# A change to a kernel

A Trainium2 kernel in raw Bass. Each change is traced through the code before it is run; then its result is given, and at the end why.

## The inputs

From the reference program:

~~~python
kernel_name = 'mk_gnn_resnorm_d2_gnn_r32_b40e53'
~~~

The reference program's inputs, by name, type and shape:

~~~text
x: float32 [1250, 512]
src: int32 [20000]
dst: int32 [20000]
edge_attr_32: float32 [20000, 32]
edge_attr_4: float32 [20000, 4]
L0_gnn_W: float32 [512, 512]
L0_gnn_b: float32 [512]
L0_gnn_a: float32 [1024, 1]
L1_gnn_W_pre0: float32 [128, 128]
L1_gnn_b_pre0: float32 [128]
L1_gnn_W_pre1: float32 [128, 128]
L1_gnn_W_nd0: float32 [128, 128]
L1_gnn_b_nd0: float32 [128]
L1_gnn_W_nd1: float32 [128, 128]
L1_gnn_W_g1: float32 [256, 256]
L1_gnn_b_g1: float32 [256]
L1_gnn_W_g2: float32 [256, 256]
L1_gnn_b_g2: float32 [256]
L1_gnn_W_f1: float32 [32, 32]
L1_gnn_W_f2: float32 [32, 512]
L1_gnn_W_s1: float32 [384, 32]
L1_gnn_W_s2: float32 [32, 512]
L1_gnn_W_o0: float32 [128, 128]
L1_gnn_b_o0: float32 [128]
L1_gnn_W_o1: float32 [128, 128]
~~~

## The kernel

This version passes the check below. Parts that the changes do not touch are left out, as marked.

~~~python
import numpy as np
import concourse.bass as bass
from concourse import mybir
from contextlib import ExitStack
F32 = mybir.dt.float32
F32R = mybir.dt.float32r
I32 = mybir.dt.int32
ALU = mybir.AluOpType
ACT = mybir.ActivationFunctionType
AX = mybir.AxisListType
N, D, E = 1250, 512, 20000
MUL, HID, EA, SH = 128, 32, 32, 4
P = 128
NB = -(-N // P)
NPAD = NB * P
LASTN = N - (NB - 1) * P
EP = 125
EC = E // EP
GE = 2 * P
NG = (E + NB * (GE - 1)) // GE
NT = 2 * NG
ROW = EA + SH + 2
IL, JD = EA, EA + SH + 1
XT = D + 2
TC, ONE = D, D + 1
TW = D + 3 * MUL
R = 4
U = 8
assert NG % U == 0 and U % R == 0
SLOPE = 0.1
EPS = 1e-5
NS = 16
assert NS * EA == 512 and EC % (2 * NS) == 0
def build(nc, x, src, dst, edge_rows, W, b, a, W_pre0, b_pre0, W_pre1, W_nd0, b_nd0, W_nd1, W_g1, b_g1,
          W_g2, b_g2, W_f1, W_f2, W_s1, W_s2, W_o0, b_o0, W_o1, out):
    ctx = ExitStack()
    with ctx:
        def sb(name, shape, dt=F32, scope=ctx):
            return scope.enter_context(nc.sbuf_tensor(name, shape, dt))
        def sem(name):
            return ctx.enter_context(nc.semaphore(name))
        def after(eng, s_, count):
            if not (isinstance(count, int) and count <= 0):
                eng.wait_ge(s_, count)
        slots_d = nc.dram_tensor("slots_d", [P * NT, ROW], F32, kind="Internal").ap()
        f_d = nc.dram_tensor("f_d", [NG * 2 * ROW, P], F32, kind="Internal").ap()
        xt_d = nc.dram_tensor("xt_d", [NPAD, XT], F32, kind="Internal").ap()
        tab_d = nc.dram_tensor("tab_d", [NPAD, TW], F32, kind="Internal").ap()
        ident = sb("ident", [P, P])
        below = sb("below", [P, P])
        ones = sb("ones", [P, P])
        iota_i = sb("iota_i", [P, P], I32)
        iota = sb("iota", [P, P])
        half = sb("half", [P, 1])
        pcol_i = sb("pcol_i", [P, 1], I32)
        pcol = sb("pcol", [P, 1])
        epsc = sb("epsc", [P, 1])
        W_sb = sb("W_sb", [P, 4, D])
        b_bc = sb("b_bc", [P, D])
# ... lines 60 to 72 left out
        ws1 = sb("ws1", [P, 3, HID])
        ws1ab = sb("ws1ab", [P, HID])
        ws1c = sb("ws1c", [P, HID])
        w2 = sb("w2", [P, D])
        gblk = sb("gblk", [P, NG], I32)
        ring = sb("ring", [P, max(R * 2 * TW, U * 2 * XT)])
        er = ring[0:EP, 0:EC * ROW].rearrange("p (c w) -> p c w", w=ROW)
        xg = ring[:, 0:U * 2 * XT].rearrange("p (r k w) -> p r k w", r=U, k=2)
        xj = ring[:, 0:R * 2 * TW].rearrange("p (r k w) -> p r k w", r=R, k=2)
        ed = sb("ed", [P, U, 2, ROW])
        xt = sb("xt", [P, NB, D])
        s_bc = sb("s_bc", [P, NB, P])
        acc = sb("acc", [P, NB, D + 1])
        x1 = sb("x1", [P, NB, D])
        selfx = xt
        p1h = sb("p1h", [P, NB, 3 * MUL], F32R)
        p1l = sb("p1l", [P, NB, 3 * MUL], F32R)
        P0 = sb("P0", [P, NB, HID])
        sorting = ExitStack()
        a_bc = sb("a_bc", [P, 2, D], scope=sorting)
        si = sb("si", [EP, 2, EC], I32, scope=sorting)
        blk_i = sb("blk_i", [EP, EC], I32, scope=sorting)
        loc_i = sb("loc_i", [EP, EC], I32, scope=sorting)
        blk = sb("blk", [EP, EC], scope=sorting)
        oh10 = sb("oh10", [EP, NB, EC], scope=sorting)
        inc = sb("inc", [EP, NB, EC], scope=sorting)
        prev = sb("prev", [EP, NB], scope=sorting)
        rowtot = sb("rowtot", [EP, NB], scope=sorting)
        ones10 = sb("ones10", [P, NB], scope=sorting)
        ngf = sb("ngf", [P, NB], scope=sorting)
        ngi = sb("ngi", [P, NB], I32, scope=sorting)
        ngincl = sb("ngincl", [P, NB], scope=sorting)
        start = sb("start", [P, NB], scope=sorting)
        off = sb("off", [P, NB], scope=sorting)
        slot = sb("slot", [EP, EC], scope=sorting)
        slot_i = sb("slot_i", [EP, EC], I32, scope=sorting)
        slot_t = sb("slot_t", [EP, EC], I32, scope=sorting)
        slot_p = sb("slot_p", [EP, EC], I32, scope=sorting)
        rowpos = sb("rowpos", [EP, EC], I32, scope=sorting)
        cnt = sb("cnt", [P, NG], scope=sorting)
        fill = sb("fill", [P, 22, ROW], scope=sorting)
        stage = sb("stage", [EP, 2, NS, ROW], scope=sorting)
        stage_pos = sb("stage_pos", [EP, 2, NS], I32, scope=sorting)
        wa = sb("wa", [P, 4, 2], scope=sorting)
        wa_bc = sb("wa_bc", [P, 2, D], scope=sorting)
# ... lines 118 to 120 left out
        wf_diag = x1[:, 0, 0:P]
# ... lines 122 to 127 left out
        ps = ctx.enter_context(nc.psum_tensor("ps", [P, 8, 512], F32))
        consts = sem("consts")
        pool_c = sem("pool_c")
        in_e = sem("in_e")
        in_x = sem("in_x")
        in_a = sem("in_a")
        in_w = sem("in_w")
        in_er = sem("in_er")
        in_f = sem("in_f")
        wf_cleared = sem("wf_cleared")
        fill_ready = sem("fill_ready")
        filled = sem("filled")
        wa_ready = sem("wa_ready")
        wabc_ready = sem("wabc_ready")
        score_ready = sem("score_ready")
        sbc_ready = sem("sbc_ready")
        rowtot_ready = sem("rowtot_ready")
        base_ready = sem("base_ready")
        xt_ready = sem("xt_ready")
        xt_out = sem("xt_out")
        vc = sem("vc")
        vn = [0]
        def link(eng, ins):
            vn[0] += 1
            ins.then_inc(vc, 1)
            eng.wait_ge(vc, vn[0])
        with nc.Block() as block:
            @block.sync
            def _(sp):
                sp.dma_start(si[:, 0, :], src.rearrange("(p c) -> p c", p=EP)).then_inc(in_e, 16)
                sp.dma_start(si[:, 1, :], dst.rearrange("(p c) -> p c", p=EP)).then_inc(in_e, 16)
                sp.dma_start(er, edge_rows.rearrange("(p c) w -> p c w", p=EP)).then_inc(in_er, 16)
                sp.wait_ge(fill_ready, 1)
                sd = slots_d.rearrange("(p t) w -> p t w", p=P)
                for c in range(NT // 22):
                    sp.dma_start(sd[:, 22 * c:22 * c + 22, :], fill[:, :, :]).then_inc(filled, 16)
                sp.wait_ge(consts, 1)
                sp.dma_start(xt[:, 0:NB - 1, :], x[0:(NB - 1) * P, :].rearrange("(b p) n -> p b n", p=P)).then_inc(in_x, 16)
                sp.dma_start(xt[0:LASTN, NB - 1, :], x[(NB - 1) * P:N, :]).then_inc(in_x, 16)
                sp.wait_ge(filled, 16 * (NT // 22))
            @block.scalar
            def _(act):
                act.dma_start(W_sb[:, :, :], W.rearrange("(c p) n -> p c n", p=P)).then_inc(in_a, 16)
                act.dma_start(a_bc[:, :, :].rearrange("p c n -> p (c n)"), a.rearrange("n o -> (o n)").partition_broadcast(P)).then_inc(in_a, 16)
                act.dma_start(b_bc[:, :], b.partition_broadcast(P)).then_inc(in_a, 16)
                act.wait_ge(wf_cleared, 1)
                for q in range(4):
                    act.dma_start(wf_diag[EA * q:EA * q + EA, HID * q:HID * q + HID], W_f1).then_inc(in_f, 16)
                act.preload_act_table_set("natural_log_exp_and_others")
            @block.gpsimd
            def _(g):
                g.memset(wf_diag, 0.0).then_inc(wf_cleared, 1)
                g.memset(xt[:, NB - 1, :], 0.0).then_inc(consts, 1)
                g.iota(iota_i[:, :], [[1, P]], base=0, channel_multiplier=0).then_inc(pool_c, 1)
                g.iota(pcol_i[:, :], [[0, 1]], base=0, channel_multiplier=1).then_inc(pool_c, 1)
                g.memset(ident[:, :], 0.0).then_inc(pool_c, 1)
                g.memset(ones[:, :], 1.0).then_inc(pool_c, 1)
                g.memset(fill[:, :, :], 0.0).then_inc(pool_c, 1)
                g.wait_ge(pool_c, 5)
                g.tensor_copy(iota[:, :], iota_i[:, :]).then_inc(pool_c, 1)
                g.tensor_copy(pcol[:, :], pcol_i[:, :]).then_inc(pool_c, 1)
                g.affine_select(out=ident[:, :], in_=ident[:, :], compare_op=ALU.not_equal, fill=1.0, base=0,
                                pattern=[[-1, P]], channel_multiplier=1).then_inc(pool_c, 1)
                g.affine_select(out=below[:, :], in_=ones[:, :], compare_op=ALU.is_gt, fill=0.0, base=0,
                                pattern=[[1, P]], channel_multiplier=-1).then_inc(pool_c, 1)
                g.memset(fill[:, :, IL], -1.0).then_inc(fill_ready, 1)
                g.memset(half[:, :], 0.5).then_inc(pool_c, 1)
                g.memset(epsc[:, :], EPS).then_inc(pool_c, 1)
                g.memset(ones10[:, :], 1.0).then_inc(pool_c, 1)
                g.memset(acc[:, :, :], 0.0).then_inc(pool_c, 1)
                g.wait_ge(pool_c, 13)
                g.affine_select(out=acc[:, NB - 1, D:D + 1], in_=acc[:, NB - 1, D:D + 1], compare_op=ALU.is_gt, fill=1.0,
                                base=LASTN, pattern=[[0, 1]], channel_multiplier=-1).then_inc(pool_c, 1)
            @block.vector
            def _(v):
                v.wait_ge(in_e, 32)
                link(v, v.tensor_scalar(blk_i[:, :], si[:, 0, :], 7, None, ALU.arith_shift_right))
                link(v, v.tensor_scalar(loc_i[:, :], si[:, 0, :], P - 1, None, ALU.bitwise_and))
                link(v, v.tensor_copy(blk[:, :], blk_i[:, :]))
                for q in range(NB):
                    ins = v.tensor_scalar(oh10[:, q, :], blk[:, :], float(q), None, ALU.is_equal)
                link(v, ins)
                v.wait_ge(pool_c, 14)
                link(v, v.tensor_tensor_scan(inc[:, :, :].rearrange("p b c -> p (b c)"),
                                             ones[0:EP, 0:1].to_broadcast([EP, NB * EC]),
                                             oh10[:, :, :].rearrange("p b c -> p (b c)"), 0.0, ALU.mult, ALU.add))
                link(v, v.memset(prev[:, 0:1], 0.0))
                link(v, v.tensor_copy(prev[:, 1:NB], inc[:, 0:NB - 1, EC - 1]))
                link(v, v.tensor_tensor(rowtot[:, :], inc[:, :, EC - 1], prev[:, :], ALU.subtract))
                v.sem_inc(rowtot_ready, 1)
                v.wait_ge(base_ready, 1)
                link(v, v.tensor_scalar(ngi[:, :], ps[:, 5, 0:NB], float(GE - 1), None, ALU.add))
                link(v, v.tensor_scalar(ngi[:, :], ngi[:, :], 8, None, ALU.arith_shift_right))
                link(v, v.tensor_copy(ngf[:, :], ngi[:, :]))
                link(v, v.tensor_tensor_scan(ngincl[:, :], ones10[:, :], ngf[:, :], 0.0, ALU.mult, ALU.add))
                link(v, v.tensor_tensor(start[:, :], ngincl[:, :], ngf[:, :], ALU.subtract))
                link(v, v.tensor_scalar(off[:, :], start[:, :], float(GE), -1.0, ALU.mult, ALU.add))
                link(v, v.tensor_tensor(off[0:EP, :], off[0:EP, :], ps[0:EP, 6, 0:NB], ALU.add))
                link(v, v.tensor_tensor(off[0:EP, :], off[0:EP, :], prev[:, :], ALU.subtract))
                link(v, v.tensor_tensor(inc[:, :, :], inc[:, :, :], off[0:EP, :].unsqueeze(2).to_broadcast([EP, NB, EC]), ALU.add))
                link(v, v.tensor_tensor(inc[:, :, :], inc[:, :, :], oh10[:, :, :], ALU.mult))
                link(v, v.tensor_reduce(slot[:, :], inc[:, :, :].rearrange("p b c -> p c b"), AX.X, ALU.add))
                link(v, v.tensor_copy(slot_i[:, :], slot[:, :]))
                link(v, v.tensor_scalar(slot_t[:, :], slot_i[:, :], 7, None, ALU.arith_shift_right))
                link(v, v.tensor_scalar(slot_p[:, :], slot_i[:, :], P - 1, None, ALU.bitwise_and))
                link(v, v.scalar_tensor_tensor(rowpos[:, :], slot_p[:, :], float(NT), slot_t[:, :], ALU.mult, ALU.add))
                v.wait_ge(in_er, 16)
                v.tensor_copy(er[:, :, IL], loc_i[:, :])
                link(v, v.tensor_copy(er[:, :, JD].bitcast(I32), si[:, 1, :]))
            @block.tensor
            def _(pe):
                pe.wait_ge(pool_c, 14)
                pe.wait_ge(rowtot_ready, 1)
                pe.matmul(ps[:, 5, 0:NB], ones[0:EP, :], rowtot[:, :], start=True, stop=True)
                pe.matmul(ps[0:EP, 6, 0:NB], below[0:EP, 0:EP], rowtot[:, :], start=True, stop=True).then_inc(base_ready, 1)
        staged = sem("staged")
        issue = sem("issue")
        scattered = [sem("scattered0"), sem("scattered1")]
        att_ready = sem("att_ready")
        att_turned = sem("att_turned")
        attT_ready = sem("attT_ready")
        hf_ready = sem("hf_ready")
        hf_abs = sem("hf_abs")
        hf_exp = sem("hf_exp")
        hf_ln = sem("hf_ln")
        hf_used = sem("hf_used")
        issue_a = sem("issue_a")
        xs_ready = sem("xs_ready")
        xs_turned = sem("xs_turned")
        xsT_ready = sem("xsT_ready")
        xw_ready = sem("xw_ready")
        NBATCH = EC // NS
        assert NBATCH == NB
        def batches(eng, step, attention, scores, embed):
            for b in range(2):
                step(b, b)
            attention()
            for b in range(2, 4):
                step(b, b - 2)
            scores()
            for b in range(4, 6):
                step(b, b - 4)
                embed(b - 4)
            with eng.Fori(3, NBATCH // 2) as i:
                for h in range(2):
                    step(i * 2 + h, h)
                    embed(i * 2 + (h - 4))
            for q in range(NB - 4, NB):
                embed(q)
        NLOADS = 20
        loads = [0]
        with nc.Block() as block:
            @block.vector
            def _(v):
                def rows(b, h):
                    cols = bass.ds(b * NS, NS)
                    after(v, scattered[h], (b - h) * (8 * NS))
                    v.tensor_scalar(stage[:, h, :, EA:ROW].bitcast(I32), er[:, cols, EA:ROW].bitcast(I32), 0, None, ALU.bitwise_or)
                    v.tensor_copy(stage_pos[:, h, :], rowpos[:, cols])
                    v.wait_ge(hf_ln, b + 1)
                    v.scalar_tensor_tensor(stage[:, h, :, 0:EA], ps[0:EP, 6, :].rearrange("p (c n) -> p c n", n=EA), 0.0,
                                           lf.rearrange("p (c n) -> p c n", n=EA), ALU.max, ALU.add).then_inc(hf_used, 1)
                    v.wait_ge(hf_used, b + 1)
                    v.sem_inc(staged, 1)
                def attention():
                    link(v, v.tensor_scalar(cnt[:, :], iota[:, 0:NG], start[:, 1:2], None, ALU.is_ge))
                    for q in range(2, NB):
                        link(v, v.scalar_tensor_tensor(cnt[:, :], iota[:, 0:NG], start[:, q:q + 1], cnt[:, :], ALU.is_ge, ALU.add))
                    link(v, v.tensor_copy(gblk[:, :], cnt[:, :]))
                    v.wait_ge(in_a, 48)
                    for c in range(4):
                        for h in range(2):
# ... lines 300 to 304 left out
                    v.sem_inc(wa_ready, 1)
                def scores():
                    v.wait_ge(wabc_ready, 2)
                    v.wait_ge(in_x, 32)
                    for q in range(NB):
                        for h in range(2):
# ... lines 311 to 315 left out
                    v.memset(xrow[:, ONE:ONE + 1], 1.0)
                    v.wait_ge(in_w, 16 * NLOADS)
                    v.tensor_tensor(ws1ab[:, :], ws1[:, 0, :], ws1[:, 1, :], ALU.add)
                    v.tensor_scalar(ws1c[:, :], ws1[:, 2, :], 1.0 / 3.0, None, ALU.mult)
                    v.tensor_scalar(w2[2 * HID:P, 3 * P:D], w2[2 * HID:P, 3 * P:D], 1.0 / 3.0 ** 0.5, None, ALU.mult)
                def embed(q):
                    v.wait_ge(xw_ready, q + 1)
                    after(v, xt_out, q * 16)
                    v.tensor_tensor(xrow[:, 0:D], ps[:, 0, :], b_bc[:, :], ALU.add)
                    v.tensor_scalar(xrow[:, TC:TC + 1], score[:, 1, bass.ds(q, 1)], 1.0, None, ALU.mult).then_inc(xt_ready, 1)
                batches(v, rows, attention, scores, embed)
            @block.gpsimd
            def _(g):
                with g.Fori(0, EC // (2 * NS)) as i:
                    for h in range(2):
                        g.wait_ge(staged, i * 2 + (h + 1))
                        g.sem_inc(issue, 1)
                        for k in range(NS):
                            g.indirect_dma_start(slots_d[:, :], bass.IndirectOffsetOnAxis(ap=stage_pos[:, h, k:k + 1], axis=0),
                                                 stage[:, h, k, :], None).then_inc(scattered[h], 16)
                for h in range(2):
                    g.wait_ge(scattered[h], 16 * NS * (EC // (2 * NS)))
            @block.scalar
            def _(act):
                def hidden_f(b, h):
                    after(act, att_turned, b)
                    act.sem_inc(issue_a, 1)
                    act.activation(att.rearrange("p (c n) -> p c n", n=EA), er[:, bass.ds(b * NS, NS), 0:EA], ACT.Copy).then_inc(att_ready, 1)
                    act.wait_ge(att_turned, b + 1)
                    after(act, hf_ready, b)
                    act.activation(attT, ps[:, 5, 0:4 * EP], ACT.Copy).then_inc(attT_ready, 1)
                    act.wait_ge(hf_ready, b + 1)
                    after(act, hf_used, b)
                    act.activation(lf, ps[0:EP, 6, :], ACT.Abs).then_inc(hf_abs, 1)
                    act.wait_ge(hf_abs, b + 1)
                    act.activation(lf, lf, ACT.Exp, scale=-1.0).then_inc(hf_exp, 1)
                    act.wait_ge(hf_exp, b + 1)
                    act.activation(lf, lf, ACT.Ln, scale=0.5, bias=half[0:EP, 0:1]).then_inc(hf_ln, 1)
                def attention():
                    def load(dst_, src_):
                        loads[0] += 1
# ... lines 357 to 368 left out
                    for q in range(4):
                        load(w2[HID * q:HID * q + HID, :], W_s2 if q < 2 else W_f2)
                    act.wait_ge(in_w, 16 * NLOADS)
                    act.wait_ge(wabc_ready, 1)
                    act.activation(wa_bc[:, :, :], ps[:, 0:2, :], ACT.Copy).then_inc(wabc_ready, 1)
                def scores():
                    act.wait_ge(sbc_ready, 1)
                    act.activation(s_bc[:, :, :].rearrange("p b n -> p (b n)"),
                                   ps[:, 2:5, :].rearrange("p b n -> p (b n)")[:, 0:NB * P], ACT.Copy).then_inc(sbc_ready, 1)
                def embed(q):
                    after(act, xs_turned, q)
                    act.sem_inc(issue_a, 1)
                    act.activation(xs, xt[:, bass.ds(q, 1), :].rearrange("p b n -> p (b n)"), ACT.Copy).then_inc(xs_ready, 1)
                    act.wait_ge(xs_turned, q + 1)
                    after(act, xw_ready, q)
                    act.activation(xsT, ps[:, 7, :], ACT.Copy).then_inc(xsT_ready, 1)
                batches(act, hidden_f, attention, scores, embed)
            @block.tensor
            def _(pe):
                pe.wait_ge(in_f, 64)
                def hidden_f(b, h):
                    pe.wait_ge(att_ready, b + 1)
                    after(pe, attT_ready, b)
                    for q in range(4):
                        mm = pe.transpose(ps[:, 5, EP * q:EP * q + EP], att[:, P * q:P * q + P], ident[0:EP, 0:EP])
                    mm.then_inc(att_turned, 1)
                    pe.wait_ge(attT_ready, b + 1)
                    after(pe, hf_used, b)
                    for q in range(4):
                        mm = pe.matmul(ps[0:EP, 6, P * q:P * q + P], attT[:, EP * q:EP * q + EP], wf_diag, start=True, stop=True)
                    mm.then_inc(hf_ready, 1)
                def attention():
                    pe.wait_ge(wa_ready, 1)
                    for h in range(2):
# ... lines 403 to 405 left out
                    mm.then_inc(wabc_ready, 1)
                def scores():
                    pe.wait_ge(score_ready, 1)
                    for q in range(NB):
                        mm = pe.matmul(ps[:, 2 + q // 4, P * (q % 4):P * (q % 4) + P],
                                       score[:, 0, q:q + 1].to_broadcast([P, P]), ident[:, :], start=True, stop=True)
                    mm.then_inc(sbc_ready, 1)
                def embed(q):
                    pe.wait_ge(xs_ready, q + 1)
                    after(pe, xsT_ready, q)
                    for c in range(4):
                        mm = pe.transpose(ps[:, 7, P * c:P * c + P], xs[:, P * c:P * c + P], ident[:, :])
                    mm.then_inc(xs_turned, 1)
                    pe.wait_ge(xsT_ready, q + 1)
                    pe.wait_ge(wabc_ready, 2)
                    after(pe, xt_ready, q)
                    for c in range(4):
                        mm = pe.matmul(ps[:, 0, :], xsT[:, P * c:P * c + P], W_sb[:, c, :], start=(c == 0), stop=(c == 3))
                    mm.then_inc(xw_ready, 1)
                batches(pe, hidden_f, attention, scores, embed)
            @block.sync
            def _(sp):
                with sp.Fori(0, NB) as q:
                    sp.wait_ge(xt_ready, q + 1)
                    sp.dma_start(xt_d[bass.ds(q * P, P), :], xrow).then_inc(xt_out, 16)
                sp.wait_ge(xt_out, 16 * NB)
            assert loads[0] == NLOADS, loads[0]
        sd2 = slots_d.rearrange("(p t) w -> p t w", p=P)
        sorting.close()
# ... lines 435 to 457 left out
        psFT = ps[0:2 * ROW, 4, 0:P]
        def pipelined(eng, *stages, count=NG, turn=U, ring=R):
            last = max(lag for lag, _ in stages)
            peel = turn * max(-(-last // turn), 1)
# ... lines 462 to 470 left out
            for i in range(count, count + last):
                for lag, step in stages:
                    if i - lag < count:
                        step(i - lag, (i - lag) % turn, (i - lag) // ring + 1)
        def pairs(eng, *stages):
            pipelined(eng, *((lag, lambda q, c, n, step=step: step(q)) for lag, step in stages), count=NB // 2, turn=1, ring=1)
        def first(g, m):
            return isinstance(g, int) and g < m
        with nc.Block() as block:
            @block.sync
            def _(sp):
                def load(g, c, n):
                    if not first(g, U):
                        sp.wait_ge(a_done, g - (U - 1))
                        sp.wait_ge(ft_turned, g - (U - 1))
                    sp.dma_start(ed[:, c, :, :], sd2[:, bass.ds(g * 2, 2), :]).then_inc(ed_in[c], 16)
                def keep_turned(g, c, n):
                    sp.wait_ge(ft_ready, g + 1)
                    sp.dma_start(f_d[bass.ds(g * (2 * ROW), 2 * ROW), :], ft[:, c, :]).then_inc(ft_out[c], 16)
                pipelined(sp, (0, load), (U - 1, keep_turned), ring=U)
                for c in range(U):
                    sp.wait_ge(ft_out[c], NG // U * 16)
            @block.gpsimd
            def _(gp):
                def gather(g, c, n):
                    if not first(g, U):
                        gp.wait_ge(row_done, g - (U - 1))
                        gp.sem_inc(issue1, 1)
                    gp.wait_ge(ed_in[c], n * 16)
                    gp.sem_inc(issue1, 1)
                    for k in range(2):
                        gp.indirect_dma_start(xg[:, c, k, :], None, xt_d[:, :],
                                              bass.IndirectOffsetOnAxis(ap=ed[:, c, k, JD:JD + 1].bitcast(I32), axis=0))\
                          .then_inc(xg_in[c], 16)
                pipelined(gp, (0, gather), ring=U)
            @block.vector
            def _(v):
# ... lines 508 to 515 left out
                def add_target(g, c, n):
                    r = c % R
                    v.wait_ge(s_done, g + 1)
                    v.wait_ge(xg_in[c], n * 32)
                    v.tensor_tensor(z[:, r, :], sv[:, r, :], xg[:, c, :, TC], ALU.add).then_inc(z_done, 1)
                def leaky(g, c, n):
                    r = c % R
                    v.wait_ge(z_done, g + 1)
                    v.scalar_tensor_tensor(zl[:, r, :], z[:, r, :], SLOPE, z[:, r, :], ALU.mult, ALU.max).then_inc(zl_done, 1)
                def weighted_rows(g, c, n):
                    r = c % R
# ... lines 527 to 531 left out
                def accumulate(g, c, n):
# ... lines 533 to 539 left out
                    v.tensor_tensor(dst_, dst_, ps[:, 2 * u:2 * u + 2, :].rearrange("p b n -> p (b n)")[:, 0:D + 1],
                                    ALU.add).then_inc(acc_done, 1)
                pipelined(v, (0, source_scores), (1, weighted_rows), (0, add_target), (2, accumulate), (0, leaky), ring=U)
            @block.scalar
            def _(act):
                def exponential(g, c, n):
                    r = c % R
                    act.wait_ge(zl_done, g + 1)
                    act.activation(ev[:, r, :], zl[:, r, :], ACT.Exp).then_inc(e_done, 1)
                def block_scores(g, c, n):
                    r = c % R
                    after(act, s_done, g - (R - 1))
                    blk_r = act.value_load(gblk[0:1, bass.ds(g, 1)], min_val=0, max_val=NB - 1)
                    act.activation(srow[:, r, :], s_bc[:, bass.ds(blk_r, 1), :].rearrange("p b n -> p (b n)"), ACT.Copy).then_inc(srow_ready, 1)
                def turned_out(g, c, n):
                    act.wait_ge(ft_turned, g + 1)
                    if not first(g, U):
                        act.wait_ge(ft_out[c], n * 16 - 16)
                    act.activation(ft[:, c, :], psFT, ACT.Copy).then_inc(ft_ready, 1)
                pipelined(act, (0, block_scores), (1, exponential), (1, turned_out), ring=U)
            @block.tensor
            def _(pe):
                def row_sums(g, c, n):
                    r = c % R
                    u = r % 2
                    pe.wait_ge(a_done, g + 1)
                    if not first(g, 2):
                        pe.wait_ge(acc_done, g - 1)
                    for k in range(2):
                        pe.matmul(ps[:, 2 * u, :], aw[:, r, k, :], xg[:, c, k, 0:D], start=(k == 0), stop=(k == 1))
                        mm = pe.matmul(ps[:, 2 * u + 1, 0:1], aw[:, r, k, :], xg[:, c, k, ONE:ONE + 1],
                                       start=(k == 0), stop=(k == 1))
                    mm.then_inc(row_done, 1)
                def turn_features(g, c, n):
                    pe.wait_ge(ed_in[c], n * 16)
                    after(pe, ft_ready, g)
                    pe.transpose(psFT, ed[:, c, :, :].rearrange("p k w -> p (k w)"), ident[:, :]).then_inc(ft_turned, 1)
                pipelined(pe, (0, turn_features), (0, row_sums), ring=U)
        sweep1.close()
# ... lines 579 to 624 left out
        with nc.Block() as block:
            @block.vector
            def _(v):
                def residual(q):
                    v.tensor_scalar(rcp[:, 0, :], acc[:, bass.ds(q * 2, 2), D], 1.0, None, ALU.mult).then_inc(rcp_ready, 1)
                    v.wait_ge(rcp_ready, q * 2 + 1)
                    v.reciprocal(rcp[:, 1, :], rcp[:, 0, :]).then_inc(rcp_ready, 1)
# ... lines 632 to 657 left out
                def squares(q):
                    v.wait_ge(xT_ready, q + 1)
                    after(v, n1_ready, q)
                    v.tensor_tensor(sq[:, :, :], xT[:, 1:4, :], xT[:, 1:4, :], ALU.mult).then_inc(sq_ready, 1)
                    v.wait_ge(sq_ready, q * 3 + 1)
                    v.tensor_tensor(sq[:, 0, :], sq[:, 0, :], sq[:, 1, :], ALU.add).then_inc(sq_ready, 1)
                    v.wait_ge(sq_ready, q * 3 + 2)
                    v.tensor_tensor(sq[:, 0, :], sq[:, 0, :], sq[:, 2, :], ALU.add).then_inc(sq_ready, 1)
                def keep_p1(q):
                    two = bass.ds(q * 2, 2)
                    v.wait_ge(pre_ready, q + 1)
                    v.tensor_scalar(p1h[:, two, :], psP1, 1.0, None, ALU.mult).then_inc(p1_split, 1)
                    v.wait_ge(p1_split, q + 1)
                    v.tensor_tensor(p1l[:, two, :], psP1, p1h[:, two, :].bitcast(F32), ALU.subtract).then_inc(p1_kept, 1)
                def gated(q):
                    v.wait_ge(gT_ready, q + 1)
                    after(v, xn_ready, q)
                    v.tensor_tensor(xgT[:, :, :], xT[:, 1:4, :], gT[:, 1, :].unsqueeze(1).to_broadcast([P, 3, GE]), ALU.mult).then_inc(xg_ready, 1)
                def table_row(q):
                    v.wait_ge(xn_ready, q + 1)
# ... lines 678 to 680 left out
                    v.tensor_copy(tabrow[:, :, P:D], psN[:, :, P:D])
                    v.tensor_tensor(tabrow[:, :, 0:P], psN[:, :, 0:P], bnd_bc[:, :].unsqueeze(1).to_broadcast([P, 2, P]), ALU.add).then_inc(row_ready, 1)
                pairs(v, (1, squares), (2, table_row), (1, keep_p1), (0, residual), (0, norm), (1, gated))
            @block.scalar
            def _(act):
                def deviation(q):
                    act.wait_ge(mv_ready, q + 1)
                    act.activation(sd_[:, :], mv[:, :, 1], ACT.Sqrt, bias=epsc[:, 0:1]).then_inc(sd_ready, 1)
                def x_out(q):
                    act.wait_ge(xtr_ready, q + 1)
# ... lines 691 to 695 left out
                def p0_out(q):
                    act.wait_ge(pre_ready, q + 1)
                    act.activation(p0T[:, :], psP0[:, 0:GE], ACT.Identity, bias=bpre[:, 0:1]).then_inc(p0T_ready, 1)
                def p1_out(q):
                    act.wait_ge(p1_kept, q + 1)
# ... lines 701 to 768 left out
            def _(sp):
                def row_out(q):
                    sp.wait_ge(row_ready, q + 1)
                    sp.dma_start(tab_d[bass.ds(q * GE, GE), :].rearrange("(k p) w -> p k w", p=P), tabrow[:, :, :]).then_inc(tab_out, 16)
                pairs(sp, (0, row_out))
                sp.wait_ge(tab_out, 16 * (NB // 2))
            @block.gpsimd
            def _(gp):
                def keep_x1(q):
                    gp.wait_ge(x1_ready, q + 1)
                    gp.tensor_copy(x1[:, bass.ds(q * 2, 2), :], x1c[:, :, :]).then_inc(x1_copied, 1)
                pairs(gp, (0, keep_x1))
                gp.wait_ge(hb_ready, NB // 2)
                gp.memset(acc[:, :, :], 0.0)
# ... lines 783 to 825 left out
            def _(sp):
                def load(g, c, n):
                    if not first(g, U):
                        sp.wait_ge(f_ready, g - (U - 1))
                        sp.wait_ge(oh_sh_ready, g - (U - 1))
                        sp.wait_ge(dot_mul, g - (U - 1))
                    sp.dma_start(ed[:, c, :, :], sd2[:, bass.ds(g * 2, 2), :]).then_inc(ed2[c], 16)
                    turned = f_d[bass.ds(g * (2 * ROW), 2 * ROW), :].rearrange("(k w) e -> k w e", k=2)
                    sp.dma_start(ilb[:, c, :].rearrange("p (k e) -> p k e", k=2), turned[:, IL, :].partition_broadcast(P)).then_inc(ed2[c], 16)
                    for k in range(2):
                        sp.dma_start(hcat[HID * (k + 2):HID * (k + 3), c, :], turned[k, 0:EA, :]).then_inc(ed2[c], 16)
                pipelined(sp, (0, load), ring=U)
# ... lines 838 to 873 left out
                    def step(g, c, n):
                        u = c % 2
                        if k == 0:
                            pe.wait_ge(msg_ready, g + 1)
                            pe.wait_ge(oh_sh_ready, g + 1)
                            after(pe, acc2_done, g)
                        pe.matmul(psA, ohs[:, u, k, 0, :], mm_sb[:, u, k, 0:D], start=(k == 0), stop=False)
                        for m in range(3):
                            pe.matmul(psA[:, P * (m + 1):P * (m + 2)], ohs[:, u, k, m + 1, :], mm_sb[:, u, k, D:D + P],
                                      start=False, stop=False)
                        mm = pe.matmul(psA[:, 0:P], oh[:, u, k, :], mm_sb[:, u, k, D + P:D + 2 * P], start=False, stop=(k == 1))
                        if k == 1:
                            mm.then_inc(sum_ready, 1)
# ... lines 887 to 921 left out
                    def step(g, c, n):
                        u = c % 2
                        act.wait_ge(oh_ready, g + 1)
                        after(act, sum_ready, g - 1)
                        for k, m in which:
                            ins = act.activation(ohs[:, u, k, m, :], oh[:, u, k, :], ACT.Copy, scale=ed[:, c, k, IL + 1 + m:IL + 2 + m])
                        if which[-1] == (1, 3):
                            ins.then_inc(oh_sh_ready, 1)
# ... lines 930 to 1064 left out
            def _(act):
                def sums_out(q):
                    act.wait_ge(oaT_ready, q + 1)
                    act.activation(yT[:, :, :], psY, ACT.Copy).then_inc(oT_ready, 1)
                def deviation(q):
                    act.wait_ge(omv_ready, q + 1)
                    act.activation(sd_[:, :], mv[:, :, 1], ACT.Sqrt, bias=epsc[:, 0:1]).then_inc(osd_ready, 1)
                act.preload_act_table_set("sqrt_and_others")
                pairs(act, (0, sums_out), (1, deviation))
            @block.gpsimd
            def _(gp):
                def with_self(q):
                    two = bass.ds(q * 2, 2)
                    after(gp, oaT_ready, q)
                    gp.tensor_tensor(ya[:, :, :], acc[:, two, 0:D], selfx[:, two, :], ALU.add).then_inc(oa_ready, 1)
                pairs(gp, (0, with_self))
# ... lines 1081 to 1099 left out
            def _(sp):
                def row_out(q):
                    sp.wait_ge(orow_ready, q + 1)
                    sp.dma_start(out[bass.ds(q * GE, GE), :].rearrange("(k p) w -> p k w", p=P), outrow[:, :, :]).then_inc(out_done, 16)
                pairs(sp, (0, row_out))
                sp.wait_ge(out_done, 16 * (NB // 2))
def kernel(x, src, dst, edge_attr_32, edge_attr_4, L0_gnn_W, L0_gnn_b, L0_gnn_a, L1_gnn_W_pre0, L1_gnn_b_pre0,
# ... lines 1107 to 1113 left out
    edge_rows = np.concatenate([ea, blank, es, blank], axis=1)
# ... lines 1115 to 1120 left out
    args = [nc.dram_tensor(n, v.shape, mybir.dt.from_np(v.dtype), kind="ExternalInput").ap() for n, v in arrays.items()]
    o = nc.dram_tensor("out", [NPAD, D], F32, kind="ExternalOutput").ap()
# ... lines 1123 to 1126 left out
~~~

## The check

Each version is built for the chip and then run in the instruction-level simulator with its race detector on. The run must end, and the outputs must be finite and agree with the reference within bounds. A version can fail by a data race, a semaphore race, a deadlock, NaN or inf, wrong values, a read of memory that it has not written, or a refusal by the build. The simulator fills memory that was never written with NaN and refuses most reads of bytes that still belong to an earlier tile.

## Change 1, to the kernel above

~~~diff
--- before.py
+++ after.py
@@ -16,6 +16,7 @@
 LASTN = N - (NB - 1) * P
 EP = 125
 EC = E // EP
+ECP = EC
 GE = 2 * P
 NG = (E + NB * (GE - 1)) // GE
 NT = 2 * NG
@@ -76,7 +77,7 @@
         w2 = sb("w2", [P, D])
         gblk = sb("gblk", [P, NG], I32)
         ring = sb("ring", [P, max(R * 2 * TW, U * 2 * XT)])
-        er = ring[0:EP, 0:EC * ROW].rearrange("p (c w) -> p c w", w=ROW)
+        er = ring[0:EP, 0:ECP * ROW].rearrange("p (c w) -> p c w", w=ROW)
         xg = ring[:, 0:U * 2 * XT].rearrange("p (r k w) -> p r k w", r=U, k=2)
         xj = ring[:, 0:R * 2 * TW].rearrange("p (r k w) -> p r k w", r=R, k=2)
         ed = sb("ed", [P, U, 2, ROW])
@@ -90,9 +91,9 @@
         P0 = sb("P0", [P, NB, HID])
         sorting = ExitStack()
         a_bc = sb("a_bc", [P, 2, D], scope=sorting)
-        si = sb("si", [EP, 2, EC], I32, scope=sorting)
+        si = sb("si", [EP, 2, ECP], I32, scope=sorting)
         blk_i = sb("blk_i", [EP, EC], I32, scope=sorting)
-        loc_i = sb("loc_i", [EP, EC], I32, scope=sorting)
+        loc_i = sb("loc_i", [EP, ECP], I32, scope=sorting)
         blk = sb("blk", [EP, EC], scope=sorting)
         oh10 = sb("oh10", [EP, NB, EC], scope=sorting)
         inc = sb("inc", [EP, NB, EC], scope=sorting)
@@ -108,7 +109,7 @@
         slot_i = sb("slot_i", [EP, EC], I32, scope=sorting)
         slot_t = sb("slot_t", [EP, EC], I32, scope=sorting)
         slot_p = sb("slot_p", [EP, EC], I32, scope=sorting)
-        rowpos = sb("rowpos", [EP, EC], I32, scope=sorting)
+        rowpos = sb("rowpos", [EP, ECP], I32, scope=sorting)
         cnt = sb("cnt", [P, NG], scope=sorting)
         fill = sb("fill", [P, 22, ROW], scope=sorting)
         stage = sb("stage", [EP, 2, NS, ROW], scope=sorting)
@@ -132,11 +133,12 @@
         in_x = sem("in_x")
         in_a = sem("in_a")
         in_w = sem("in_w")
-        in_er = sem("in_er")
+        in_er = [sem("in_er0"), sem("in_er1")]
         in_f = sem("in_f")
         wf_cleared = sem("wf_cleared")
         fill_ready = sem("fill_ready")
         filled = sem("filled")
+        in_d = sem("in_d")
         wa_ready = sem("wa_ready")
         wabc_ready = sem("wabc_ready")
         score_ready = sem("score_ready")
@@ -151,95 +153,6 @@
             vn[0] += 1
             ins.then_inc(vc, 1)
             eng.wait_ge(vc, vn[0])
-        with nc.Block() as block:
-            @block.sync
-            def _(sp):
-                sp.dma_start(si[:, 0, :], src.rearrange("(p c) -> p c", p=EP)).then_inc(in_e, 16)
-                sp.dma_start(si[:, 1, :], dst.rearrange("(p c) -> p c", p=EP)).then_inc(in_e, 16)
-                sp.dma_start(er, edge_rows.rearrange("(p c) w -> p c w", p=EP)).then_inc(in_er, 16)
-                sp.wait_ge(fill_ready, 1)
-                sd = slots_d.rearrange("(p t) w -> p t w", p=P)
-                for c in range(NT // 22):
-                    sp.dma_start(sd[:, 22 * c:22 * c + 22, :], fill[:, :, :]).then_inc(filled, 16)
-                sp.wait_ge(consts, 1)
-                sp.dma_start(xt[:, 0:NB - 1, :], x[0:(NB - 1) * P, :].rearrange("(b p) n -> p b n", p=P)).then_inc(in_x, 16)
-                sp.dma_start(xt[0:LASTN, NB - 1, :], x[(NB - 1) * P:N, :]).then_inc(in_x, 16)
-                sp.wait_ge(filled, 16 * (NT // 22))
-            @block.scalar
-            def _(act):
-                act.dma_start(W_sb[:, :, :], W.rearrange("(c p) n -> p c n", p=P)).then_inc(in_a, 16)
-                act.dma_start(a_bc[:, :, :].rearrange("p c n -> p (c n)"), a.rearrange("n o -> (o n)").partition_broadcast(P)).then_inc(in_a, 16)
-                act.dma_start(b_bc[:, :], b.partition_broadcast(P)).then_inc(in_a, 16)
-                act.wait_ge(wf_cleared, 1)
-                for q in range(4):
-                    act.dma_start(wf_diag[EA * q:EA * q + EA, HID * q:HID * q + HID], W_f1).then_inc(in_f, 16)
-                act.preload_act_table_set("natural_log_exp_and_others")
-            @block.gpsimd
-            def _(g):
-                g.memset(wf_diag, 0.0).then_inc(wf_cleared, 1)
-                g.memset(xt[:, NB - 1, :], 0.0).then_inc(consts, 1)
-                g.iota(iota_i[:, :], [[1, P]], base=0, channel_multiplier=0).then_inc(pool_c, 1)
-                g.iota(pcol_i[:, :], [[0, 1]], base=0, channel_multiplier=1).then_inc(pool_c, 1)
-                g.memset(ident[:, :], 0.0).then_inc(pool_c, 1)
-                g.memset(ones[:, :], 1.0).then_inc(pool_c, 1)
-                g.memset(fill[:, :, :], 0.0).then_inc(pool_c, 1)
-                g.wait_ge(pool_c, 5)
-                g.tensor_copy(iota[:, :], iota_i[:, :]).then_inc(pool_c, 1)
-                g.tensor_copy(pcol[:, :], pcol_i[:, :]).then_inc(pool_c, 1)
-                g.affine_select(out=ident[:, :], in_=ident[:, :], compare_op=ALU.not_equal, fill=1.0, base=0,
-                                pattern=[[-1, P]], channel_multiplier=1).then_inc(pool_c, 1)
-                g.affine_select(out=below[:, :], in_=ones[:, :], compare_op=ALU.is_gt, fill=0.0, base=0,
-                                pattern=[[1, P]], channel_multiplier=-1).then_inc(pool_c, 1)
-                g.memset(fill[:, :, IL], -1.0).then_inc(fill_ready, 1)
-                g.memset(half[:, :], 0.5).then_inc(pool_c, 1)
-                g.memset(epsc[:, :], EPS).then_inc(pool_c, 1)
-                g.memset(ones10[:, :], 1.0).then_inc(pool_c, 1)
-                g.memset(acc[:, :, :], 0.0).then_inc(pool_c, 1)
-                g.wait_ge(pool_c, 13)
-                g.affine_select(out=acc[:, NB - 1, D:D + 1], in_=acc[:, NB - 1, D:D + 1], compare_op=ALU.is_gt, fill=1.0,
-                                base=LASTN, pattern=[[0, 1]], channel_multiplier=-1).then_inc(pool_c, 1)
-            @block.vector
-            def _(v):
-                v.wait_ge(in_e, 32)
-                link(v, v.tensor_scalar(blk_i[:, :], si[:, 0, :], 7, None, ALU.arith_shift_right))
-                link(v, v.tensor_scalar(loc_i[:, :], si[:, 0, :], P - 1, None, ALU.bitwise_and))
-                link(v, v.tensor_copy(blk[:, :], blk_i[:, :]))
-                for q in range(NB):
-                    ins = v.tensor_scalar(oh10[:, q, :], blk[:, :], float(q), None, ALU.is_equal)
-                link(v, ins)
-                v.wait_ge(pool_c, 14)
-                link(v, v.tensor_tensor_scan(inc[:, :, :].rearrange("p b c -> p (b c)"),
-                                             ones[0:EP, 0:1].to_broadcast([EP, NB * EC]),
-                                             oh10[:, :, :].rearrange("p b c -> p (b c)"), 0.0, ALU.mult, ALU.add))
-                link(v, v.memset(prev[:, 0:1], 0.0))
-                link(v, v.tensor_copy(prev[:, 1:NB], inc[:, 0:NB - 1, EC - 1]))
-                link(v, v.tensor_tensor(rowtot[:, :], inc[:, :, EC - 1], prev[:, :], ALU.subtract))
-                v.sem_inc(rowtot_ready, 1)
-                v.wait_ge(base_ready, 1)
-                link(v, v.tensor_scalar(ngi[:, :], ps[:, 5, 0:NB], float(GE - 1), None, ALU.add))
-                link(v, v.tensor_scalar(ngi[:, :], ngi[:, :], 8, None, ALU.arith_shift_right))
-                link(v, v.tensor_copy(ngf[:, :], ngi[:, :]))
-                link(v, v.tensor_tensor_scan(ngincl[:, :], ones10[:, :], ngf[:, :], 0.0, ALU.mult, ALU.add))
-                link(v, v.tensor_tensor(start[:, :], ngincl[:, :], ngf[:, :], ALU.subtract))
-                link(v, v.tensor_scalar(off[:, :], start[:, :], float(GE), -1.0, ALU.mult, ALU.add))
-                link(v, v.tensor_tensor(off[0:EP, :], off[0:EP, :], ps[0:EP, 6, 0:NB], ALU.add))
-                link(v, v.tensor_tensor(off[0:EP, :], off[0:EP, :], prev[:, :], ALU.subtract))
-                link(v, v.tensor_tensor(inc[:, :, :], inc[:, :, :], off[0:EP, :].unsqueeze(2).to_broadcast([EP, NB, EC]), ALU.add))
-                link(v, v.tensor_tensor(inc[:, :, :], inc[:, :, :], oh10[:, :, :], ALU.mult))
-                link(v, v.tensor_reduce(slot[:, :], inc[:, :, :].rearrange("p b c -> p c b"), AX.X, ALU.add))
-                link(v, v.tensor_copy(slot_i[:, :], slot[:, :]))
-                link(v, v.tensor_scalar(slot_t[:, :], slot_i[:, :], 7, None, ALU.arith_shift_right))
-                link(v, v.tensor_scalar(slot_p[:, :], slot_i[:, :], P - 1, None, ALU.bitwise_and))
-                link(v, v.scalar_tensor_tensor(rowpos[:, :], slot_p[:, :], float(NT), slot_t[:, :], ALU.mult, ALU.add))
-                v.wait_ge(in_er, 16)
-                v.tensor_copy(er[:, :, IL], loc_i[:, :])
-                link(v, v.tensor_copy(er[:, :, JD].bitcast(I32), si[:, 1, :]))
-            @block.tensor
-            def _(pe):
-                pe.wait_ge(pool_c, 14)
-                pe.wait_ge(rowtot_ready, 1)
-                pe.matmul(ps[:, 5, 0:NB], ones[0:EP, :], rowtot[:, :], start=True, stop=True)
-                pe.matmul(ps[0:EP, 6, 0:NB], below[0:EP, 0:EP], rowtot[:, :], start=True, stop=True).then_inc(base_ready, 1)
         staged = sem("staged")
         issue = sem("issue")
         scattered = [sem("scattered0"), sem("scattered1")]
@@ -256,7 +169,7 @@
         xs_turned = sem("xs_turned")
         xsT_ready = sem("xsT_ready")
         xw_ready = sem("xw_ready")
-        NBATCH = EC // NS
+        NBATCH = ECP // NS
         assert NBATCH == NB
         def batches(eng, step, attention, scores, embed):
             for b in range(2):
@@ -279,10 +192,49 @@
         with nc.Block() as block:
             @block.vector
             def _(v):
+                v.wait_ge(in_e, 16)
+                link(v, v.tensor_scalar(blk_i[:, :], si[:, 0, :], 7, None, ALU.arith_shift_right))
+                link(v, v.tensor_scalar(loc_i[:, :], si[:, 0, :], P - 1, None, ALU.bitwise_and))
+                link(v, v.tensor_copy(blk[:, :], blk_i[:, :]))
+                for q in range(NB):
+                    ins = v.tensor_scalar(oh10[:, q, :], blk[:, :], float(q), None, ALU.is_equal)
+                link(v, ins)
+                v.wait_ge(pool_c, 14)
+                link(v, v.tensor_tensor_scan(inc[:, :, :].rearrange("p b c -> p (b c)"),
+                                             ones[0:EP, 0:1].to_broadcast([EP, NB * EC]),
+                                             oh10[:, :, :].rearrange("p b c -> p (b c)"), 0.0, ALU.mult, ALU.add))
+                link(v, v.memset(prev[:, 0:1], 0.0))
+                link(v, v.tensor_copy(prev[:, 1:NB], inc[:, 0:NB - 1, EC - 1]))
+                link(v, v.tensor_tensor(rowtot[:, :], inc[:, :, EC - 1], prev[:, :], ALU.subtract))
+                v.sem_inc(rowtot_ready, 1)
+                v.wait_ge(base_ready, 1)
+                link(v, v.tensor_scalar(ngi[:, :], ps[:, 3, 0:NB], float(GE - 1), None, ALU.add))
+                link(v, v.tensor_scalar(ngi[:, :], ngi[:, :], 8, None, ALU.arith_shift_right))
+                link(v, v.tensor_copy(ngf[:, :], ngi[:, :]))
+                link(v, v.tensor_tensor_scan(ngincl[:, :], ones10[:, :], ngf[:, :], 0.0, ALU.mult, ALU.add))
+                link(v, v.tensor_tensor(start[:, :], ngincl[:, :], ngf[:, :], ALU.subtract))
+                link(v, v.tensor_scalar(off[:, :], start[:, :], float(GE), -1.0, ALU.mult, ALU.add))
+                link(v, v.tensor_tensor(off[0:EP, :], off[0:EP, :], ps[0:EP, 4, 0:NB], ALU.add))
+                link(v, v.tensor_tensor(off[0:EP, :], off[0:EP, :], prev[:, :], ALU.subtract))
+                for q in range(NB):
+                    ins = v.scalar_tensor_tensor(inc[:, q, :], inc[:, q, :], off[0:EP, q:q + 1], oh10[:, q, :], ALU.add, ALU.mult)
+                link(v, ins)
+                link(v, v.tensor_reduce(slot[:, :], inc[:, :, :].rearrange("p b c -> p c b"), AX.X, ALU.add))
+                link(v, v.tensor_copy(slot_i[:, :], slot[:, :]))
+                link(v, v.tensor_scalar(slot_t[:, :], slot_i[:, :], 7, None, ALU.arith_shift_right))
+                link(v, v.tensor_scalar(slot_p[:, :], slot_i[:, :], P - 1, None, ALU.bitwise_and))
+                link(v, v.scalar_tensor_tensor(rowpos[:, :], slot_p[:, :], float(NT), slot_t[:, :], ALU.mult, ALU.add))
                 def rows(b, h):
                     cols = bass.ds(b * NS, NS)
+                    if isinstance(b, int) and b == 0:
+                        v.wait_ge(in_d, 16)
+                        v.wait_ge(in_er[0], 16)
+                    if isinstance(b, int) and b == 2:
+                        v.wait_ge(in_er[1], 16)
                     after(v, scattered[h], (b - h) * (8 * NS))
-                    v.tensor_scalar(stage[:, h, :, EA:ROW].bitcast(I32), er[:, cols, EA:ROW].bitcast(I32), 0, None, ALU.bitwise_or)
+                    v.tensor_copy(stage[:, h, :, IL], loc_i[:, cols])
+                    v.tensor_copy(stage[:, h, :, JD].bitcast(I32), si[:, 1, cols])
+                    v.tensor_copy(stage[:, h, :, IL + 1:IL + 1 + SH], er[:, cols, IL + 1:IL + 1 + SH])
                     v.tensor_copy(stage_pos[:, h, :], rowpos[:, cols])
                     v.wait_ge(hf_ln, b + 1)
                     v.scalar_tensor_tensor(stage[:, h, :, 0:EA], ps[0:EP, 6, :].rearrange("p (c n) -> p c n", n=EA), 0.0,
@@ -326,6 +278,29 @@
                 batches(v, rows, attention, scores, embed)
             @block.gpsimd
             def _(g):
+                g.memset(wf_diag, 0.0).then_inc(wf_cleared, 1)
+                g.memset(xt[:, NB - 1, :], 0.0).then_inc(consts, 1)
+                g.iota(iota_i[:, :], [[1, P]], base=0, channel_multiplier=0).then_inc(pool_c, 1)
+                g.iota(pcol_i[:, :], [[0, 1]], base=0, channel_multiplier=1).then_inc(pool_c, 1)
+                g.memset(ident[:, :], 0.0).then_inc(pool_c, 1)
+                g.memset(ones[:, :], 1.0).then_inc(pool_c, 1)
+                g.memset(fill[:, :, :], 0.0).then_inc(pool_c, 1)
+                g.wait_ge(pool_c, 5)
+                g.tensor_copy(iota[:, :], iota_i[:, :]).then_inc(pool_c, 1)
+                g.tensor_copy(pcol[:, :], pcol_i[:, :]).then_inc(pool_c, 1)
+                g.affine_select(out=ident[:, :], in_=ident[:, :], compare_op=ALU.not_equal, fill=1.0, base=0,
+                                pattern=[[-1, P]], channel_multiplier=1).then_inc(pool_c, 1)
+                g.affine_select(out=below[:, :], in_=ones[:, :], compare_op=ALU.is_gt, fill=0.0, base=0,
+                                pattern=[[1, P]], channel_multiplier=-1).then_inc(pool_c, 1)
+                g.memset(fill[:, :, IL], -1.0).then_inc(fill_ready, 1)
+                g.memset(half[:, :], 0.5).then_inc(pool_c, 1)
+                g.memset(epsc[:, :], EPS).then_inc(pool_c, 1)
+                g.memset(ones10[:, :], 1.0).then_inc(pool_c, 1)
+                g.memset(acc[:, :, :], 0.0).then_inc(pool_c, 1)
+                g.wait_ge(pool_c, 13)
+                g.affine_select(out=acc[:, NB - 1, D:D + 1], in_=acc[:, NB - 1, D:D + 1], compare_op=ALU.is_gt, fill=1.0,
+                                base=LASTN, pattern=[[0, 1]], channel_multiplier=-1).then_inc(pool_c, 1)
+                g.wait_ge(filled, 16 * (NT // 22))
                 with g.Fori(0, EC // (2 * NS)) as i:
                     for h in range(2):
                         g.wait_ge(staged, i * 2 + (h + 1))
@@ -337,7 +312,16 @@
                     g.wait_ge(scattered[h], 16 * NS * (EC // (2 * NS)))
             @block.scalar
             def _(act):
+                act.wait_ge(wf_cleared, 1)
+                for q in range(4):
+                    act.dma_start(wf_diag[EA * q:EA * q + EA, HID * q:HID * q + HID], W_f1).then_inc(in_f, 16)
+                act.preload_act_table_set("natural_log_exp_and_others")
                 def hidden_f(b, h):
+                    if isinstance(b, int) and b == 0:
+                        act.wait_ge(in_er[0], 16)
+                        act.wait_ge(pool_c, 14)
+                    if isinstance(b, int) and b == 2:
+                        act.wait_ge(in_er[1], 16)
                     after(act, att_turned, b)
                     act.sem_inc(issue_a, 1)
                     act.activation(att.rearrange("p (c n) -> p c n", n=EA), er[:, bass.ds(b * NS, NS), 0:EA], ACT.Copy).then_inc(att_ready, 1)
@@ -385,6 +369,10 @@
                 batches(act, hidden_f, attention, scores, embed)
             @block.tensor
             def _(pe):
+                pe.wait_ge(pool_c, 14)
+                pe.wait_ge(rowtot_ready, 1)
+                pe.matmul(ps[:, 3, 0:NB], ones[0:EP, :], rowtot[:, :], start=True, stop=True)
+                pe.matmul(ps[0:EP, 4, 0:NB], below[0:EP, 0:EP], rowtot[:, :], start=True, stop=True).then_inc(base_ready, 1)
                 pe.wait_ge(in_f, 64)
                 def hidden_f(b, h):
                     pe.wait_ge(att_ready, b + 1)
@@ -425,6 +413,22 @@
                 batches(pe, hidden_f, attention, scores, embed)
             @block.sync
             def _(sp):
+                si_cols = slice(0, EC)
+                sp.dma_start(si[:, 0, si_cols], src.rearrange("(p c) -> p c", p=EP)).then_inc(in_e, 16)
+                sp.dma_start(si[:, 1, si_cols], dst.rearrange("(p c) -> p c", p=EP)).then_inc(in_d, 16)
+                rows = edge_rows.rearrange("(p c) w -> p c w", p=EP)
+                sp.dma_start(er[:, 0:2 * NS, :], rows[:, 0:2 * NS, :]).then_inc(in_er[0], 16)
+                sp.wait_ge(fill_ready, 1)
+                sd = slots_d.rearrange("(p t) w -> p t w", p=P)
+                for c in range(NT // 22):
+                    sp.dma_start(sd[:, 22 * c:22 * c + 22, :], fill[:, :, :]).then_inc(filled, 16)
+                sp.dma_start(er[:, 2 * NS:EC, :], rows[:, 2 * NS:EC, :]).then_inc(in_er[1], 16)
+                sp.dma_start(W_sb[:, :, :], W.rearrange("(c p) n -> p c n", p=P)).then_inc(in_a, 16)
+                sp.dma_start(a_bc[:, :, :].rearrange("p c n -> p (c n)"), a.rearrange("n o -> (o n)").partition_broadcast(P)).then_inc(in_a, 16)
+                sp.dma_start(b_bc[:, :], b.partition_broadcast(P)).then_inc(in_a, 16)
+                sp.wait_ge(consts, 1)
+                sp.dma_start(xt[:, 0:NB - 1, :], x[0:(NB - 1) * P, :].rearrange("(b p) n -> p b n", p=P)).then_inc(in_x, 16)
+                sp.dma_start(xt[0:LASTN, NB - 1, :], x[(NB - 1) * P:N, :]).then_inc(in_x, 16)
                 with sp.Fori(0, NB) as q:
                     sp.wait_ge(xt_ready, q + 1)
                     sp.dma_start(xt_d[bass.ds(q * P, P), :], xrow).then_inc(xt_out, 16)
~~~

### Trace

1. Hunks in order.
   - `ECP = EC`, so 160. It replaces EC in the shapes of `er`, `si`, `loc_i`, `rowpos` and in NBATCH.
   - `in_er` becomes a list of two semaphores. `in_d` is new.
   - The first Block is removed, and with it the barrier that followed it.
   - Vector receives the sorting prologue. The counts move from PSUM banks 5 and 6 to 3 and 4. The two whole-tensor operations on `inc` become ten `scalar_tensor_tensor`. `rows` fills `stage` from `loc_i`, `si` and `er`.
   - GpSimd receives the constants, then `wait_ge(filled, ...)`.
   - Scalar receives the `wf_diag` loads and waits inside `hidden_f`.
   - Tensor receives the two count matmuls.
   - Sync receives all bulk loads, the `W_sb`, `a_bc` and `b_bc` loads among them.

2. Shapes. EC = 20000/125 = 160, NBATCH = 160/16 = 10 and NB = ceil(1250/128) = 10, so the assert holds. `er` takes 160*38 = 6080 floats of a ring row of max(7168, 8224). No buffer grows.

3. Sync and the fills. NG = (20000 + 2550)//256 = 88, NT = 176, so there are eight fill DMAs and `filled` ends at 128. Does a scatter into `slots_d` race with them now that the barrier is gone? GpSimd runs `g.wait_ge(filled, 16 * (NT // 22))`, which is 128, before its Fori. The total is the full increment of all eight, so every fill has landed before the first scatter.

4. `fill` itself. The memset to 0.0 is the fifth increment of `pool_c`. GpSimd waits for 5, then writes column IL and raises `fill_ready`. Sync waits for that before reading `fill`, so both writes come first.

5. The `pool_c` count: five before the wait; then iota, pcol, ident and below give 9; half, epsc, ones10 and acc give 13; the last select gives 14. Who reads these without the barrier? Vector waits for 14 before the scan and before its reads of `ones10` and `iota`. Tensor's first line is `pe.wait_ge(pool_c, 14)`, ahead of `ones`, `below` and `ident`. Scalar waits for 14 in `hidden_f` at b = 0, ahead of `half`. Each consumer engine has its own wait. `hidden_f` is first called with the Python int 0, so the isinstance branch is emitted.

6. The `si` loads. `in_e` now has one DMA and the prologue waits for 16 before reading `si[:, 0, :]`. Row 1 goes to `in_d`, waited for at 16 in `rows(0)` before `si[:, 1, cols]`. One DMA per semaphore means that 16 cannot be reached by another transfer's partial increments, the danger the Trainium skill's DMA page names.

7. The `er` halves. `in_er[0]` covers columns 0..31, which are batches 0 and 1. `in_er[1]` covers 32..159, batches 2..9. Vector and Scalar each wait for half 0 at b = 0 and half 1 at b = 2. The Fori starts at 3, so b = 6..9, after both waits. A middle trip, i = 3, h = 1, gives b = 7, columns 112..127: covered. Nothing but the DMAs writes `er` now, so Scalar's read of 0:EA and Vector's read of 33:37 meet no writer.

8. `stage` contents. Written columns: 0..31 by the softplus line, 32 from `loc_i`, 33..36 from `er`, 37 from `si`. All 38 columns are written. `edge_rows` is ea, blank, es, blank, so es lies at 33..36, the same offsets. The int32 copies hold values under 1250, below the 2^24 limit to which the skill says VectorE is exact; `loc_i` converts to fp32 as the old copy into `er` did. The bit patterns in JD are denormal as floats, but source and destination are both I32 on that copy. `loc_i` and `rowpos` come from linked operations.

9. Reuse of `stage`. At b = 2, h = 0, the wait is `scattered[0]` >= 2*128 = 256, which equals 16 scatters of 16. At b = 9, h = 1, it is 8*128 = 1024, four rounds. The new copies stand after this `after` line, so no scatter is still reading that half. `staged` is raised after `hf_used` at b + 1, whose instruction follows all the copies on the FIFO vector queue.

10. The `inc` rewrite: (inc + off[q]) * oh10, the same arithmetic as the two removed lines. The scalar is a [125, 1] fp32 SBUF pointer and all operands start at partition 0, so no quadrants differ. `off` is linked before. The ten writes touch disjoint slices; the link is on the last, and the skill calls the engine strict FIFO, so the reduction reads finished slices. `oh10` was linked long before.

11. PSUM. Counts are in banks 3 and 4; `base_ready` is on the second matmul, and matmuls complete in program order. Could Tensor write these banks again while Vector reads? `hidden_f` writes 5 and 6, `embed` 0 and 7. `scores` writes 2..4 but waits for `score_ready`, which Vector raises in its `scores` phase (raising line left out), after its linked reads of 3 and 4. Moving off 5 and 6 is needed, since Tensor can transpose into bank 5 while Vector still reads the counts; that overlap now touches different banks.

12. `wf_diag`: memset, `wf_cleared`, Scalar waits, four DMAs to `in_f`, Tensor waits for 64 before `hidden_f`. The table preload precedes the first activation.

13. `W_sb`, `a_bc`, `b_bc`: three DMAs make 48. Vector waits for 48 in `attention`. Tensor reads `W_sb` only after `wabc_ready` 2, downstream of `wa_ready`, which Vector raises after that wait. `xt`: Sync waits for `consts` before loading over the memset; Vector waits for `in_x` 32 in `scores`; Scalar's `embed` follows its `sbc_ready` wait, downstream of `score_ready`.

14. The aliases `att`, `lf`, `attT`, `xs` and `xrow` are in left-out lines. Whether one overlaps a prologue buffer cannot be read. Scalar's first write follows `pool_c` 14, which orders it after every GpSimd constant write.

15. Cycles? GpSimd reaches `fill_ready` with only its own waits. Sync then issues everything up to `consts`, already given, before the `xt_ready` loop. Vector needs `base_ready`, Tensor needs `rowtot_ready`, which Vector raises earlier. Tensor's `in_f` needs only `wf_cleared`. `rows(0)` needs `hf_ln`, fed by Scalar and Tensor, neither of which needs `staged`. `rows(2)` needs scatters, which need `filled` and `staged` 1. No ring closes.

16. Weighing. No fault was found in the printed lines. The riskiest new access is the scatter into `slots_d` in the same Block as the fills, closed by GpSimd's wait for `filled` at 128; next is Scalar's read of `er`, closed by the two `in_er` waits. What remains is the unseen aliasing. The forecast is a pass.

Verdict before the run: it passes the check (chance of passing: 86 in 100).

### Result

The version passed the check. It also gave the right result on a Trainium2 chip.

## Why change 1 passed

A near version failed with a data race:

~~~text
PsumBankConflict: PSUM bank conflict (core 0): DVE READ(ps) and the earlier PE WRITE(ps) both use PSUM bank 5, partitions 0-31, and nothing orders them: the earlier instruction is PE instruction #6 and engine DVE is only synchronized with PE instructions through #2.
Prior Instruction I-779 :  PE Matmult out=[dt.float32@ps_set+2935:[[4096, 128], [1, 125]]] in=[dt.float32@ident_set:[[128, 125], [1, 125]], dt.float32@x1_set+896:[[5120, 125], [1, 128]]] start_tensor_calc=True stop_tensor_calc=True is_transpose=True tile_size=(128, 128) tile_position=(0, 0)  update:S[att_turned]++1
[cut]
~~~

From that version to this one:

~~~diff
--- before.py
+++ after.py
@@ -209,5 +209,5 @@
                 v.sem_inc(rowtot_ready, 1)
                 v.wait_ge(base_ready, 1)
-                link(v, v.tensor_scalar(ngi[:, :], ps[:, 5, 0:NB], float(GE - 1), None, ALU.add))
+                link(v, v.tensor_scalar(ngi[:, :], ps[:, 3, 0:NB], float(GE - 1), None, ALU.add))
                 link(v, v.tensor_scalar(ngi[:, :], ngi[:, :], 8, None, ALU.arith_shift_right))
                 link(v, v.tensor_copy(ngf[:, :], ngi[:, :]))
@@ -215,5 +215,5 @@
                 link(v, v.tensor_tensor(start[:, :], ngincl[:, :], ngf[:, :], ALU.subtract))
                 link(v, v.tensor_scalar(off[:, :], start[:, :], float(GE), -1.0, ALU.mult, ALU.add))
-                link(v, v.tensor_tensor(off[0:EP, :], off[0:EP, :], ps[0:EP, 6, 0:NB], ALU.add))
+                link(v, v.tensor_tensor(off[0:EP, :], off[0:EP, :], ps[0:EP, 4, 0:NB], ALU.add))
                 link(v, v.tensor_tensor(off[0:EP, :], off[0:EP, :], prev[:, :], ALU.subtract))
                 for q in range(NB):
@@ -372,6 +372,6 @@
                 pe.wait_ge(pool_c, 14)
                 pe.wait_ge(rowtot_ready, 1)
-                pe.matmul(ps[:, 5, 0:NB], ones[0:EP, :], rowtot[:, :], start=True, stop=True)
-                pe.matmul(ps[0:EP, 6, 0:NB], below[0:EP, 0:EP], rowtot[:, :], start=True, stop=True).then_inc(base_ready, 1)
+                pe.matmul(ps[:, 3, 0:NB], ones[0:EP, :], rowtot[:, :], start=True, stop=True)
+                pe.matmul(ps[0:EP, 4, 0:NB], below[0:EP, 0:EP], rowtot[:, :], start=True, stop=True).then_inc(base_ready, 1)
                 pe.wait_ge(in_f, 64)
                 def hidden_f(b, h):
~~~

With the first Block gone, `hidden_f` can run while Vector is still turning the counts into slot positions. Scalar needs only `wf_cleared`, `in_er[0]` and `pool_c` before its first copy into `att`. Tensor, past its count matmuls and `in_f`, then transposes into `ps[:, 5, ...]` and multiplies into bank 6. Nothing in that path waits for Vector's reads of the counts.

The near version kept the counts in banks 5 and 6. Its message names a Vector read of bank 5 against the transpose that raises `att_turned`, PE instruction #6, which it calls the earlier of the two: in that run the overwrite came before the read. Vector was synchronized only through #2, likely the second count matmul, which raises `base_ready`. That wait orders the read after the counts, and does not hold back the next write of the bank. Bank 6 had the same exposure by the code; no message shows it.

Here `ps[:, 3, 0:NB]` and `ps[0:EP, 4, 0:NB]` keep the counts clear of banks 5 and 6. Banks 3 and 4 are next written in `scores`, behind `pe.wait_ge(score_ready, 1)`, downstream of Vector's linked reads. In the kernel before the change, both count reads ended in the first Block, ahead of `hidden_f`.

The deciding rule is the PSUM page's: two engines may not touch one bank and quadrant unordered. The message applies it.

The trace in hindsight. The forecast was right. Step 11 decided it: it saw that Tensor may transpose into bank 5 while Vector still reads the counts, and that banks 3 and 4 wait behind `score_ready`. Steps 11 and 13 rested on the left-out line that raises `score_ready`, and step 14 left the aliases of `att`, `lf`, `attT`, `xs` and `xrow` open. The near version's message shows the transpose's input inside `x1`, so `att` lies there. The pass shows that the checker found no harmful overlap for the others.

To carry over. When two Blocks are merged, for each PSUM bank that the first one used, look for a wait that holds the next Tensor write to that bank until the earlier reads are done; a wait that only starts the read does not do that.
